# A change to a kernel

A Trainium2 kernel in raw Bass. Each change is traced through the code before it is run; then its result is given, and at the end why.

## The inputs

From the reference program:

~~~python
kernel_name = 'mk_macaron_d1_jaxref_r8_69a1c3'
~~~

The reference program's inputs, by name, type and shape:

~~~text
L0_attn_x: float32 [4, 1024, 128]
L0_attn_Wq: float32 [128, 128]
L0_attn_bq: float32 [128]
L0_attn_Wk: float32 [128, 128]
L0_attn_bk: float32 [128]
L0_attn_Wv: float32 [128, 128]
L0_attn_bv: float32 [128]
L0_attn_Wq2: float32 [128, 128]
L0_attn_bq2: float32 [128]
L0_attn_Wk2: float32 [128, 128]
L0_attn_bk2: float32 [128]
L0_attn_Wv2: float32 [128, 128]
L0_attn_bv2: float32 [128]
L0_attn_Wo: float32 [128, 128]
L0_attn_bo: float32 [128]
L0_attn_gamma: float32 [128]
L0_attn_beta: float32 [128]
L0_ffn_gate_w: float32 [8, 128]
L0_ffn_w1: float32 [8, 128, 512]
L0_ffn_b1: float32 [8, 512]
L0_ffn_w2: float32 [8, 512, 128]
L0_ffn_b2: float32 [8, 128]
~~~

## The kernel

This version passes the check below. Parts that the changes do not touch are left out, as marked.

~~~python
from contextlib import ExitStack
import concourse.bass as bass
from concourse import mybir
P = 128
B, L, D = 4, 1024, 128
E, F, TOPK = 8, 512, 2
H, DH = 16, 8
J = L // P
NC = TOPK * J
PB = 2
NQ = 2 * B // PB
NCP = PB * NC
PAIRS = PB * L * TOPK
FC = F // P
NT = (PAIRS - E) // P + E
SLOTS = NT * P
ET = PB * L // P
TURN = 4
NTP = NT + TURN
ROW = 2 * D + 8
PARTS = [(0, 8), (8, 20), (20, 32), (32, NT)]
CUTS = [lo - 3 for lo, _ in PARTS[1:]]
SEL = 256.0
XS = 16.0
EPS_FFN, EPS_ATTN_OUT, EPS_QK = 1e-5, 1e-3, 1e-6
ALU = mybir.AluOpType
ACT = mybir.ActivationFunctionType
AX = mybir.AxisListType.X
F32, F16, I32 = mybir.dt.float32, mybir.dt.float16, mybir.dt.int32
U32, U8, BF16 = mybir.dt.uint32, mybir.dt.uint8, mybir.dt.bfloat16
HALF = 2
RMAX = bass.bass_isa.ReduceOp.max
def macaron(nc, A_x, Wq, bq, Wk, bk, Wv, bv, Wq2, bq2, Wk2, bk2, Wv2, bv2, Wo, bo, gamma, beta,
            gate_w, w1, b1, w2, b2, out):
    with ExitStack() as ctx:
        def sb(name, shape, dt=F32):
            return ctx.enter_context(nc.sbuf_tensor(name, shape, dt))
        def ps(name, shape, dt=F32):
            return ctx.enter_context(nc.psum_tensor(name, shape, dt))
        def sem(name):
            return ctx.enter_context(nc.semaphore(name))
        s_w1_in = sem("w1_in")
        s_w2_in = sem("w2_in")
        s_w1_last_in = sem("w1_last_in")
        s_w1_less = sem("w1_less")
        s_b2_in = sem("b2_in")
        s_gate_in = sem("gate_in")
        s_wqkv_in = sem("wqkv_in")
        s_wqkv2_in = sem("wqkv2_in")
        s_wo_in = sem("wo_in")
        s_bcol_in = sem("bcol_in")
        s_brow_in = sem("brow_in")
        s_blank = sem("blank")
        s_consts = sem("consts")
        s_dve_order = sem("dve_order")
        s_absmax = sem("absmax")
        s_absmax_row = sem("absmax_row")
        s_largest = sem("largest")
        s_largest_all = sem("largest_all")
        s_scales = sem("scales")
        s_w1_hi = sem("w1_hi")
        s_w2_hi = sem("w2_hi")
        s_w1_lo = sem("w1_lo")
        s_w2_lo = sem("w2_lo")
        s_b2_hi = sem("b2_hi")
        s_b2_lo = sem("b2_lo")
        s_sel16 = sem("sel16")
        s_b2_zero = sem("b2_zero")
        s_gate_ps = sem("gate_ps")
        s_gate_sb = sem("gate_sb")
        s_wT_ps = sem("wT_ps")
        s_wT_sb = sem("wT_sb")
        s_wf_ps = sem("wf_ps")
        s_wf_sb = sem("wf_sb")
        s_bf_ps = sem("bf_ps")
        s_bf_sb = sem("bf_sb")
        s_route_stats = sem("route_stats")
        s_attn_stats = sem("attn_stats")
        s_xn = sem("xn")
        s_xhi = sem("xhi")
        s_xs_rows = sem("xs_rows")
        s_xnT_ps = sem("xnT_ps")
        s_xnT_sb = sem("xnT_sb")
        s_logits = sem("logits")
        s_zs = sem("zs")
        s_ez = sem("ez")
        s_e2 = sem("e2")
        s_z2 = sem("z2")
        s_tile_counts = sem("tile_counts")
        s_prefix = sem("prefix")
        s_eids = sem("eids")
        s_gates = sem("gates")
        s_gT_ps = sem("gT_ps")
        s_gT_sb = sem("gT_sb")
        s_b2_ps = sem("b2_ps")
        s_b2_added = sem("b2_added")
        s_pos = sem("pos")
        s_xT_ps = sem("xT_ps")
        s_xT_sb = sem("xT_sb")
        s_h_ps = sem("h_ps")
        s_h_hi = sem("h_hi")
        s_h_lo = sem("h_lo")
        s_y_ps = sem("y_ps")
        s_y_sb = sem("y_sb")
        s_added = sem("added")
        s_half_added = sem("half_added")
        s_ids = sem("ids")
        s_kept = sem("kept")
        s_comb = sem("comb")
        s_xa = [sem("xa_even"), sem("xa_odd")]
        s_xaT_ps = sem("xaT_ps")
        s_xaT_sb = sem("xaT_sb")
        s_v_ps = sem("v_ps")
        s_v_sb = sem("v_sb")
        s_q_ps = sem("q_ps")
        s_k_ps = sem("k_ps")
        s_eq = sem("eq")
        s_ek = sem("ek")
        s_fq = sem("fq")
        s_fk = sem("fk")
        s_s_ps = sem("s_ps")
        s_s_sb = sem("s_sb")
        s_o_ps = sem("o_ps")
        s_o_sb = sem("o_sb")
        s_oT_ps = sem("oT_ps")
        s_oT_sb = sem("oT_sb")
        s_res_ps = sem("res_ps")
        s_wo_ps = sem("wo_ps")
        s_yn = sem("yn")
        s_x2 = sem("x2")
        s_beta = sem("beta")
        s_out_stored = sem("out_stored")
        s_xn = [sem("xn_even"), sem("xn_odd")]
        s_xnT_sb = [sem("xnT_sb_even"), sem("xnT_sb_odd")]
        x_in = [sem(f"x_in{b}") for b in range(B)]
        blanked = [sem(f"blanked{q}") for q in range(NQ)]
        scattered = [[sem(f"scattered{q}{k}") for k in range(PB)] for q in range(NQ)]
        gathered = [sem(f"gathered{i}") for i in range(2)]
        rest_gathered = [sem(f"rest_gathered{i}") for i in range(2)]
        slots_in = [sem(f"slots_in{k}") for k in range(len(PARTS))]
        y_out = [sem(f"y_out{k}") for k in range(len(PARTS))]
        xs_dram = [nc.dram_tensor(f"xs_dram{q}", [SLOTS, ROW], F16).ap() for q in range(NQ)]
        y_dram = [nc.dram_tensor(f"y_dram{q}", [PAIRS + SLOTS, D], F32).ap() for q in range(NQ)]
# ... lines 144 to 183 left out
        st = sb("st", [P, B * J, 6])
        lnw = sb("lnw", [P, 8, B * J])
        lni = sb("lni", [P, B * J], I32)
        xn = sb("xn", [P, 2, J, D])
# ... lines 188 to 213 left out
        LB = [ps(f"LB{i}", [P, 512]) for i in range(4)]
# ... lines 215 to 217 left out
        def grid(a):
            return a.rearrange("p (i j d) -> p i j d", i=2, j=J)
        class Attention:
            def __init__(self, wide, columns, banks, m):
                self.qk = wide[0]
                self.tmp = wide[1]
                self.xaT, self.vT = columns[:, 0:L], columns[:, L:2 * L]
                self.bank = banks
                self.exps = xn[:, m]
                self.sbd, self.qks, self.rq = sbd[:, m], qks[:, m], rq[:, m]
            def tiles(self, i):
                return self.bank[i].rearrange("p (j d) -> p j d", j=4)
        numbers = xs[:].bitcast(I32)[:, :, D:D + 1]
# ... lines 231 to 233 left out
        AT = [Attention((grid(wraw2[:, NC * D:]), grid(wraw[:, 2 * L:])), wraw[:, 0:2 * L], [LB[i][:] for i in range(4)], 0),
              Attention((later_rows, grid(yg[1].rearrange("p c d -> p (c d)"))),
                        yall[:].rearrange("p t d -> p (t d)")[:, 0:2 * L], [hp[0][:], hp[1][:], yp[:], xTp[:].bitcast(F32)], 1)]
        def xnT(q):
            return [xnT_even[:], yg[1].rearrange("p c d -> p (c d)")[:, 0:L] if q < 2 else AT[1 - q % 2].vT]
        w1_last = yall[:].rearrange("p t d -> p (t d)")[:, 0:E * F]
        one_hi, one_lo = xs[:, :, D - 1:D], xs[:, :, 2 * D - 1:2 * D]
        def route_banks(q):
            even = AT[0].bank[0:2]
            return ([even, AT[1].bank[0:2]], LB[2], LB[1 if q == 1 else 3]) if q < NQ - 1 else ([even, AT[0].bank[2:4]], LB[0], LB[1])
        def loads(i):
            return [(0, J)] if i < 2 * B - PB else [(0, J // 2), (J // 2, J)]
        def pairs_place(i):
            return yall[:, NC:2 * NC, :] if i == 3 else yg[i % PB]
        def xb(b):
            return x[:, b * J:(b + 1) * J, :]
        PLAN = [("S", 0), ("N", 0), ("S", 1), ("X", 0), ("N", 1), ("K", 0), ("X", 1), ("W",), ("K", 1), ("L",), ("C", 0), ("C", 1),
                ("I", 0), ("M", 0), ("S", 2), ("N", 2), ("X", 2), ("T", 1), ("A", 1), ("K", 2), ("I", 1), ("M", 1),
                ("S", 3), ("N", 3), ("C", 2), ("C", 3), ("F",)]
        EARLY = 12
        ADD_AT = {1: 9, 3: 21}
        INPUT_AT = 33
        nth = [1, 2, 4, 3]
        SPLIT_BY_DVE = 1
        TURN_AT, COPY_AT, LOGITS_AT, CHOOSE_AT = 1, 3, 5, 9
        def batches(q):
            return [q % 2 * PB, q % 2 * PB + 1]
        def attentions(h):
            return sorted(batches(h), key=lambda b: nth[b])
        def steps(engine, first, turn, step, cuts, n=2):
            first()
            step(0, 0)
            starts = sorted({1, *cuts})
            for start, end in zip(starts, starts[1:] + [NT - 2]):
                for before in cuts.get(start, []):
                    before()
                if start < end:
                    with engine.Fori(start, end - n + 1, n) as t:
                        turn(t, n)
            turn(NT - 2, 2)
        def beyond(t):
            return isinstance(t, int) and t >= NT
        block = ctx.enter_context(nc.Block())
        @block.sync
        def _(sp):
            def load_x(b):
                sp.dma_start(xb(b), A_x[b].rearrange("(p j) h -> p j h", j=J)).then_inc(x_in[b], 16)
# ... lines 281 to 291 left out
            def blank(q):
                sp.dma_start(xs_dram[q].rearrange("(p t) c -> p t c", t=NT), xsort[:]).then_inc(blanked[q], 16)
# ... lines 294 to 309 left out
            def load_slots(q):
                for landed in scattered[q]:
                    sp.wait_ge(landed, 16 * NC)
                if q == 0:
                    for k in range(NQ - 1):
                        sp.wait_ge(blanked[k], 16)
                src = xs_dram[q].rearrange("(p t) c -> p t c", t=NT)
                for k, (lo, hi) in enumerate(PARTS):
                    if q:
                        sp.wait_ge(s_xT_ps, NT * (q - 1) + hi)
                        sp.wait_ge(s_kept, q)
                    sp.dma_start(xsort[:, lo:hi, :], src[:, lo:hi, :]).then_inc(slots_in[k], 16)
            def load_y(i):
                q, k = i // PB, i % PB
                for (lo, hi), done in zip(PARTS, y_out):
                    sp.wait_ge(done, 16 * (hi - lo) * (q + 1))
                src = y_dram[q][k * L * TOPK:(k + 1) * L * TOPK, :].rearrange("(p c) d -> p c d", c=NC)
                for (lo, hi), done in zip(loads(i), (gathered, rest_gathered)):
                    pairs = slice(lo * TOPK, hi * TOPK)
                    sp.dma_start(pairs_place(i)[:, pairs, :], src[:, pairs, :]).then_inc(done[k], 16)
            def store_x(b, lo=0, hi=J):
                sp.dma_start(out[b].rearrange("(p j) h -> p j h", j=J)[:, lo:hi, :], xb(b)[:, lo:hi, :]).then_inc(s_out_stored, 16)
# ... lines 332 to 339 left out
            load_slots(2)
            sp.wait_ge(s_x2, 4)
            load_slots(3)
            load_y(4)
# ... lines 344 to 360 left out
            def order(ins):
                nonlocal n
                n += 1
                ins.then_inc(s_consts, 1)
                pool.wait_ge(s_consts, n)
# ... lines 366 to 388 left out
            def less_last():
                pool.wait_ge(s_w1_in, 32)
                pool.wait_ge(s_w1_last_in, 16)
                g.tensor_tensor(wraw[0:D - 1, :], wraw[0:D - 1, :], w1_last[0:D - 1, :], ALU.subtract).then_inc(s_w1_less, 1)
            def ones_again(q):
                nonlocal n_ids
                lo, hi = batches(q)[0] * J, (batches(q)[1] + 1) * J
                g.memset(one_hi[:, lo:hi], XS).then_inc(s_ids, 1)
                g.memset(one_lo[:, lo:hi], 0.0).then_inc(s_ids, 1)
                n_ids += 2
            def split_rows(q):
                for k, b in enumerate(batches(q)):
                    pool.wait_ge(s_xhi, PB * q + k + 1)
                    dst = xs[:, b * J:(b + 1) * J, :]
                    g.tensor_tensor(dst[:, :, D:2 * D - 1], xn[:, k, :, 0:D - 1], dst[:, :, 0:D - 1], ALU.subtract).then_inc(s_xs_rows, 1)
            def number(q, k, choice):
                nonlocal n_ids
                n_ids += 1
                b = batches(q)[k]
                g.iota(numbers[:, b * J:(b + 1) * J, :], [[TOPK, J]], base=k * L * TOPK + choice, channel_multiplier=NC)\
                    .then_inc(s_ids, 1)
                pool.wait_ge(s_ids, n_ids)
            def scatter_rows(q, k, choice):
                b = batches(q)[k]
                for j in range(J):
                    c = (k * TOPK + choice) * J + j
                    g.indirect_dma_start(
                        out=xs_dram[q], out_offset=bass.IndirectOffsetOnAxis(ap=rows[:, q, c:c + 1], axis=0),
                        in_=xs[:, b * J + j, :], in_offset=None).then_inc(scattered[q][k], 16)
# ... lines 418 to 432 left out
            def keep_numbers(q):
                for landed in slots_in:
                    pool.wait_ge(landed, 16 * (q + 1))
                g.tensor_copy(kept_numbers[:, q, :].unsqueeze(2), slot_numbers).then_inc(s_kept, 1)
                pool.wait_ge(s_kept, q + 1)
            def scatter_results(q, start=0, end=NT):
                for (lo, hi), done in zip(PARTS, y_out):
                    for t in range(max(lo, start), min(hi, end)):
                        pool.wait_ge(s_y_sb, q * NT + t + 1)
                        g.indirect_dma_start(
                            out=y_dram[q], out_offset=bass.IndirectOffsetOnAxis(ap=kept_numbers[:, q, t:t + 1], axis=0),
                            in_=yall[:, t, :], in_offset=None).then_inc(done, 16)
            def beta_added(b):
                pool.wait_ge(s_brow_in, 16 * 5)
                pool.wait_ge(s_xa[b % 2], b // PB + 1)
                g.tensor_tensor(xb(b), xb(b), brow[:, 4, :].unsqueeze(1).broadcast_to([P, J, D]), ALU.add).then_inc(s_beta, 1)
# ... lines 449 to 471 left out
        def _(pe):
            mm, tr = nc.tensor.matmul, nc.tensor.transpose
            word = pe.alloc_register("experts_of_tiles")
            def setup():
                pe.wait_ge(s_consts, 10)
                pe.wait_ge(s_gate_in, 16)
                tr(LB[0][:, 0:E], gate_sb[:], ident[0:E, 0:E]).then_inc(s_gate_ps, 1)
            def fold():
                pe.wait_ge(s_wqkv_in, 16 * 3)
                for i in range(3):
                    last = tr(LB[1][:, i * D:(i + 1) * D], wq_sb[:, i, :], ident[:])
                last.then_inc(s_wT_ps, 1)
                pe.wait_ge(s_wT_sb, 1)
                pe.wait_ge(s_wqkv2_in, 16 * 3)
                for i in range(3):
                    last = mm(LB[1][:, i * D:(i + 1) * D], wqT[:, i, :], wq2_sb[:, i, :], start=True, stop=True)
                last.then_inc(s_wf_ps, 1)
            def fold_biases():
                pe.wait_ge(s_bcol_in, 16 * 4)
                for i in range(2):
                    mm(LB[3][:, i * D:(i + 1) * D], bcol[:, i:i + 1].broadcast_to([P, P]), wq2_sb[:, i, :], start=True, stop=True)
                mm(LB[3][:, 2 * D:2 * D + 1], wq2_sb[:, 2, :], bcol[:, 2:3], start=True, stop=True).then_inc(s_bf_ps, 1)
            def largest():
                pe.wait_ge(s_absmax, 1)
                pe.wait_ge(s_zs, 1)
                tr(LB[2][0:3, 0:P], amax[:], ident[:]).then_inc(s_absmax_row, 1)
                pe.wait_ge(s_largest, 1)
                mm(LB[2][:, 0:3], amax_row[:].broadcast_to([3, P]), ident[0:3, 0:3], start=True, stop=True).then_inc(s_largest_all, 1)
            def weights_ready():
                fold()
                largest()
                pe.wait_ge(s_eids, 1)
                fold_biases()
            def turn_rows(q):
                if q >= 2:
                    pe.wait_ge(s_x2, PB * (q - 1))
                else:
                    pe.wait_ge(s_gate_sb, 1)
                for p in (1, 0):
                    pe.wait_ge(s_xn[p], q + 1)
                    for j in range(J):
                        last = tr(route_banks(q)[0][p][j // 4][:, (j % 4) * P:(j % 4 + 1) * P], xn[:, p, j, :], ident[:])
                    last.then_inc(s_xnT_ps, 1)
            def logits(q):
                if q == 1:
                    pe.wait_ge(s_zs, 1)
                for p in (0, 1) if q == 0 else (1, 0):
                    b = batches(q)[p]
                    pe.wait_ge(s_xnT_sb[p], q + 1)
                    for j in range(J):
                        last = mm(route_banks(q)[1][:, (b * J + j) * E:(b * J + j + 1) * E], xnT(q)[p][:, j * P:(j + 1) * P], gateT[:],
                                  start=True, stop=True)
                    last.then_inc(s_logits, 1)
            def choose(q):
                if q == 1:
                    pe.wait_ge(s_wf_sb, 1)
                pe.wait_ge(s_tile_counts, q + 1)
                for k, lhs in enumerate((tri, ones)):
                    last = mm(route_banks(q)[2][:, k * E:(k + 1) * E], lhs[:], incl[:, :, NCP - 1], start=True, stop=True)
                last.then_inc(s_prefix, 1)
            def ffn(i):
                g0 = i * NT
                slots = xsort[:].rearrange("p t c -> p (t c)")
                def fetch(t):
                    pe.reg_load(word, eids[0:1, bass.ds(t + g0, 1)])
                def experts(n):
                    w = pe.snap(word)
                    return [pe.snap((w // E ** k if k else w) % E) for k in range(n)]
                def slot_rows(t):
                    return [slots[:, bass.ds(t * ROW + k * D, D)] for k in range(2)]
                def weights(table, e):
                    pick = sel_bytes[:, bass.ds(e * (P * HALF), P * HALF)].bitcast(F16)
                    return pick, [[table[:, bass.ds(e * (2 * F * HALF) + (part * F + c * P) * HALF, P * HALF)].bitcast(F16)
                                   for part in range(2)] for c in range(FC)]
                def address(aps, stationary):
                    for ap in aps:
                        pe.lower_ap(ap, for_matmul_weights=stationary)
                def turn(t, src):
                    for k in range(2):
                        last = tr(xTp[:, k * P:(k + 1) * P], src[k], ident16[:])
                    last.then_inc(s_xT_ps, 1)
                def up(t, p, w, src):
                    pe.wait_ge(s_xT_sb, t + (g0 + 1))
                    hi, lo = xT[:, p, 0:P], xT[:, p, P:2 * P]
                    for c, (wh, wl) in enumerate(w):
                        o = hp[p][:, c * P:(c + 1) * P]
                        mm(o, wh, hi, start=True, stop=False)
                        mm(o, wh, lo, start=False, stop=False)
                        last = mm(o, wl, hi, start=False, stop=True)
                        if c == 0 and not beyond(t + 1):
                            turn(t + 1, src)
                    last.then_inc(s_h_ps, 1)
                def down(t, p, pick, w):
                    if isinstance(t, int) and t == 0:
                        pe.wait_ge(s_h_hi, g0 + 1)
                    else:
                        pe.wait_ge(s_y_sb, t + g0)
                    for c, (wh, wl) in enumerate(w):
                        for part in (wh, wl):
                            mm(yp[:, 0:D], hh[:, p, c * P:(c + 1) * P], part, start=(c == 0 and part is wh), stop=False)
                    mm(yp[:, 0:D], pick, b2s[:], start=False, stop=False)
                    pe.wait_ge(s_h_lo, t + (g0 + 1))
                    for c, (wh, wl) in enumerate(w):
                        last = mm(yp[:, 0:D], hl[:, p, c * P:(c + 1) * P], wh, start=False, stop=(c == FC - 1))
                    last.then_inc(s_y_ps, 1)
                def one_step(t, p, e_now, e_next):
                    if not beyond(t + 1):
                        _, w1e = weights(w1_bytes, e_next)
                        address([part for chunk in w1e for part in chunk], True)
                    src = slot_rows(t + 2) if not beyond(t + 2) else []
                    address(src, True)
                    if not beyond(t + 1):
                        up(t + 1, 1 - p, w1e, src)
                    pick, w2e = weights(w2_bytes, e_now)
                    address([part for chunk in w2e for part in chunk], False)
                    address([pick], True)
                    down(t, p, pick, w2e)
                def step(t, p):
                    e = experts(2)
                    fetch(t + 1)
                    one_step(t, p, e[0], e[1])
                def turn_of(t, n):
                    e = experts(n + 1)
                    for k in range(n):
                        if k == 1 and not beyond(t + n):
                            fetch(t + n)
                        one_step(t + k, (1 + k) % 2, e[k], e[k + 1])
                def part_landed(k):
                    pe.wait_ge(slots_in[k], 16 * (i + 1))
                def first():
                    pe.wait_ge(s_eids, i + 1)
                    if i == 0:
                        pe.wait_ge(s_w1_hi, 1)
                        pe.wait_ge(s_w1_lo, 1)
                        pe.wait_ge(s_sel16, 1)
                    part_landed(0)
                    if i == 2:
                        pe.wait_ge(s_yn, B)
                    turn(0, slot_rows(0))
                    fetch(0)
                    up(0, 0, weights(w1_bytes, experts(1)[0])[1], slot_rows(1))
                    if i == 0:
                        pe.wait_ge(s_w2_hi, 1)
                        pe.wait_ge(s_b2_lo, 1)
                        pe.wait_ge(s_w2_lo, 1)
                cuts = {t: [lambda k=k: part_landed(k)] for k, t in enumerate(CUTS, 1)}
                if i == 2:
                    cuts.setdefault(TURN_AT, []).append(lambda: turn_rows(i + 1))
                    cuts.setdefault(LOGITS_AT, []).append(lambda: logits(i + 1))
                    cuts.setdefault(CHOOSE_AT, []).append(lambda: choose(i + 1))
                steps(pe, first, turn_of, step, cuts, TURN)
            def tile(t, j):
                return t.bank[j // 4][:, (j % 4) * P:(j % 4 + 1) * P]
            def attention_input(bs):
                for b in bs:
                    t = AT[b % 2]
                    pe.wait_ge(s_xa[b % 2], b // PB + 1)
                    for j in range(J):
                        last = tr(tile(t, j), t.tmp[:, 0, j, :], ident[:])
                    last.then_inc(s_xaT_ps, 1)
            def attend(bs):
                pe.wait_ge(s_wo_in, 16)
                def row(r):
                    return r.unsqueeze(1).broadcast_to([P, 4, D])
                def keys_and_queries(b, t):
                    pe.wait_ge(s_xaT_sb, nth[b])
                    if b == 2:
                        pe.wait_ge(s_pos, 3)
                    for i, bank, done in ((1, 2, s_k_ps), (0, 0, s_q_ps)):
                        for k in range(2):
                            mm(t.bank[bank + k], ones3[:], row(rows3[:, i, :]), start=True, stop=False)
                        for j in range(J):
                            last = mm(tile(t, 4 * bank + j), t.xaT[:, j * P:(j + 1) * P], wf[:, i, :], start=False, stop=(j % 4 == 3))
                        last.then_inc(done, 1)
                def states_and_values(b, t):
                    pe.wait_ge(s_fk, nth[b])
                    pe.wait_ge(s_fq, nth[b])
                    for j in range(J):
                        last = mm(t.bank[2][:, 0:P], t.qk[:, 1, j, :], t.qk[:, 0, j, :], start=(j == 0), stop=(j == J - 1))
                    last.then_inc(s_s_ps, 1)
                    for k in range(2):
                        last = mm(t.bank[k], wf[:, 2, :], t.xaT[:, k * 512:(k + 1) * 512], start=True, stop=True)
                    last.then_inc(s_v_ps, 1)
                def heads(b, t):
                    pe.wait_ge(s_s_sb, nth[b])
                    pe.wait_ge(s_v_sb, nth[b])
                    for j in range(J):
                        last = mm(tile(t, j), t.vT[:, j * P:(j + 1) * P], t.sbd, start=True, stop=True)
                    last.then_inc(s_o_ps, 1)
                def residual(b, t):
                    for k in range(2):
                        mm(t.bank[2 + k], ones3[:], row(rows3[:, 2, :]), start=True, stop=False)
                    for j in range(J):
                        last = mm(tile(t, J + j), t.xaT[:, j * P:(j + 1) * P], ident[:], start=False, stop=False)
                    last.then_inc(s_res_ps, 1)
                def head_columns(b, t):
                    pe.wait_ge(s_o_sb, nth[b])
                    for j in range(J):
                        last = tr(tile(t, j), t.tmp[:, 1, j, :], ident[:])
                    last.then_inc(s_oT_ps, 1)
                def output(b, t):
                    pe.wait_ge(s_oT_sb, nth[b])
                    for j in range(J):
                        last = mm(tile(t, J + j), t.xaT[:, j * P:(j + 1) * P], wo_sb[:], start=False, stop=(j % 4 == 3))
                    last.then_inc(s_wo_ps, 1)
                first, second = [(b, AT[b % 2]) for b in bs]
                for b in (first, second):
                    keys_and_queries(*b)
                for b in (first, second):
                    states_and_values(*b)
                heads(*first)
                heads(*second)
                for b in (first, second):
                    residual(*b)
                    head_columns(*b)
                output(*first)
                output(*second)
            setup()
            for job in PLAN:
# ... lines 691 to 705 left out
        def _(act):
            a = nc.scalar.activation
            def setup():
                act.wait_ge(s_gate_ps, 1)
                a(gateT[:], LB[0][:, 0:E], ACT.Copy, scale=1.0 / XS).then_inc(s_gate_sb, 1)
            def fold():
                act.wait_ge(s_wT_ps, 1)
                a(wqT[:].rearrange("p i d -> p (i d)"), LB[1][:, 0:3 * D], ACT.Copy).then_inc(s_wT_sb, 1)
                act.wait_ge(s_wf_ps, 1)
                a(wf[:].rearrange("p i d -> p (i d)"), LB[1][:, 0:3 * D], ACT.Copy).then_inc(s_wf_sb, 1)
            def split_weights():
                act.wait_ge(s_scales, 1)
                a(w1s.rearrange("p (e k f) -> p e k f", e=E, k=2)[:, :, 0, :], wraw[:].rearrange("p (e f) -> p e f", e=E),
                  ACT.Copy, scale=scl[:, 0:1]).then_inc(s_w1_hi, 1)
                a(b2s[0:E, :], b2raw[0:E, :], ACT.Copy, scale=scl[0:E, 12:13])
                a(b2h[32:40, :], b2raw[32:40, :], ACT.Copy, scale=scl[32:40, 12:13]).then_inc(s_b2_hi, 1)
                a(w2s.rearrange("p (e k f) -> p e k f", e=E, k=2)[:, :, 0, :], wraw2[:].rearrange("p (e f) -> p e f", e=E),
                  ACT.Copy, scale=scl[:, 1:2]).then_inc(s_w2_hi, 1)
            def normalise(dst, src, lo, last_sem, m=J):
                for j in range(m):
                    last = a(dst[:, j, :], src[:, j, :], ACT.Identity, scale=lnw[:, 5, lo + j:lo + j + 1],
                             bias=lnw[:, 6, lo + j:lo + j + 1])
                if last_sem is not None:
                    last.then_inc(last_sem, 1)
            def evacuate(dst, banks, sem):
                for k in range(2):
                    last = a(dst[:, k * 512:(k + 1) * 512], banks[k][:, :], ACT.Copy)
                last.then_inc(sem, 1)
            def normal_rows(q):
                b, odd = batches(q)
                act.wait_ge(s_route_stats, q + 1)
                if q:
                    act.wait_ge(s_xnT_ps, PB * q)
                    act.wait_ge(s_xs_rows, PB * q - 1)
                normalise(xn[:, 0], xb(b), b * J, s_xn[0])
                high_rows(q, b)
            def turned_rows(q):
                b, odd = batches(q)
                act.wait_ge(s_xnT_ps, PB * (q + 1))
                if q:
                    act.wait_ge(s_logits, PB * q - 1)
                evacuate(xnT(q)[0], AT[0].bank, s_xnT_sb[0])
                high_rows(q, odd)
            def choose(q):
                b, odd = batches(q)
                act.wait_ge(s_zs, q + 1)
                lo, hi = b * J, (odd + 1) * J
                a(zl[:, 1, lo:hi, :], zl[:, 0, lo:hi, :], ACT.Exp).then_inc(s_ez, 1)
                act.wait_ge(s_z2, q + 1)
                a(small[:, 3, lo:hi], small[:, 2, lo:hi], ACT.Exp).then_inc(s_e2, 1)
            def high_rows(q, b):
                act.wait_ge(s_xn[b % 2], q + 1)
                if q >= 2:
                    act.wait_ge(scattered[q - 2][b % 2], 16 * NC)
                a(xs[:, b * J:(b + 1) * J, 0:D - 1], xn[:, b % 2, :, 0:D - 1], ACT.Copy).then_inc(s_xhi, 1)
            def ffn(i):
                g0 = i * NT
                results = yall[:].rearrange("p t c -> p (t c)")
                def high(t, p):
                    act.wait_ge(s_h_ps, t + (g0 + 1))
                    a(hh[:, p, :], hp[p][:], ACT.Relu).then_inc(s_h_hi, 1)
                def part_free(k):
                    if i:
                        act.wait_ge(y_out[k], 16 * (PARTS[k][1] - PARTS[k][0]) * i)
                def result(t):
                    act.wait_ge(s_y_ps, t + (g0 + 1))
                    if isinstance(t, int) and t == 0:
                        part_free(0)
                    a(results[:, bass.ds(t * D, D)], yp[:, 0:D], ACT.Copy, scale=scl[:, 3:4]).then_inc(s_y_sb, 1)
                def step(t, p):
                    if not beyond(t + 1):
                        high(t + 1, 1 - p)
                    result(t)
                def two_steps(t):
                    step(t, 1)
                    step(t + 1, 0)
                cuts = {t: [lambda k=k: part_free(k)] for k, t in enumerate(CUTS, 1)}
                if i == 2:
                    cuts.setdefault(COPY_AT, []).append(lambda: turned_rows(i + 1))
                    cuts.setdefault(CHOOSE_AT, []).append(lambda: choose(i + 1))
                if i == 1:
                    b = attentions(0)[0]
                    for k in range(2):
                        cuts.setdefault(INPUT_AT + 2 * k, []).append(lambda k=k: attention_rows(b, k))
                steps(act, lambda: high(0, 0), lambda t, n: two_steps(t), step, cuts)
            def attention_rows(b, k):
                act.wait_ge(s_attn_stats, b // PB * 2 + 1)
                half = slice(4 * k, 4 * k + 4)
                normalise(AT[b % 2].tmp[:, 0, half], xb(b)[:, half, :], b * J + 4 * k, s_xa[b % 2] if k else None, 4)
            def attention_input(bs):
                def columns(b, t):
                    act.wait_ge(s_xaT_ps, nth[b])
                    if b % 2:
                        for (lo, hi), done in zip(PARTS, y_out):
                            act.wait_ge(done, 16 * (hi - lo) * PB)
                    evacuate(t.xaT, t.bank, s_xaT_sb)
                first, second = [(b, AT[b % 2]) for b in bs]
                columns(*first)
                columns(*second)
            def attend(bs):
                if bs[0]:
                    act.wait_ge(s_xs_rows, PB * 3)
                def exponentials(b, t, ready, bank, done):
                    act.wait_ge(ready, nth[b])
                    for k in range(2):
                        last = a(t.exps.rearrange("p j d -> p (j d)")[:, k * 512:(k + 1) * 512], t.bank[bank + k], ACT.Exp, bias=minus1[:])
                    last.then_inc(done, 1)
                def of_keys(b, t):
                    exponentials(b, t, s_k_ps, 2, s_ek)
                def of_queries(b, t):
                    act.wait_ge(s_fk, nth[b])
                    exponentials(b, t, s_q_ps, 0, s_eq)
                def values(b, t):
                    act.wait_ge(s_v_ps, nth[b])
                    for k in range(2):
                        last = a(t.vT[:, k * 512:(k + 1) * 512], t.bank[k], ACT.Identity, bias=bvcol[:])
                    last.then_inc(s_v_sb, 1)
                def head_columns(b, t):
                    act.wait_ge(s_oT_ps, nth[b])
                    act.wait_ge(s_res_ps, nth[b])
                    evacuate(t.xaT, t.bank, s_oT_sb)
                def outputs(b, t):
                    act.wait_ge(s_attn_stats, b // PB * 2 + 2)
                    for k in range(2):
                        normalise(t.tmp[:, 1, 4 * k:4 * k + 4, :], t.tiles(2 + k), b * J + 4 * k, s_yn if k else None, 4)
                first, second = [(b, AT[b % 2]) for b in bs]
                for step in (of_keys, of_queries):
                    step(*first)
                    step(*second)
                for step in (values, head_columns, outputs):
                    step(*first)
                    step(*second)
            setup()
            for job in PLAN:
                if job[0] == "N":
                    normal_rows(job[1])
                elif job[0] == "X":
                    turned_rows(job[1])
                elif job[0] == "A":
                    for b in attentions(job[1]):
                        for k in range(2):
                            attention_rows(b, k)
                elif job[0] == "I":
                    attention_input(attentions(job[1]))
                elif job[0] == "K":
                    choose(job[1])
                elif job[0] == "W":
                    fold()
                    split_weights()
                elif job[0] == "C":
                    ffn(job[1])
                elif job[0] == "M":
                    act.wait_ge(s_bf_sb, 1)
                    attend(attentions(job[1]))
        @block.vector
        def _(dve):
            v = nc.vector
            n = 0
            def link(ins):
                nonlocal n
                n += 1
                ins.then_inc(s_dve_order, 1)
                dve.wait_ge(s_dve_order, n)
            def setup():
                v.memset(minus1[:], -1.0)
                v.memset(b2s[:].bitcast(U32), 0)
                v.memset(rows3[:].bitcast(U32), 0)
                v.memset(ones3[:], 1.0)
            def power(src, dst, by):
                link(v.tensor_scalar(scl[:, src:src + 1], scl[:, src:src + 1], 1e-15, 1e15, ALU.max, ALU.min))
                bits = scl[:].bitcast(U32)
                link(v.tensor_scalar(bits[:, src:src + 1], bits[:, src:src + 1], 0x7F800000, 0x7F800000,
                                     ALU.bitwise_and, ALU.bitwise_xor))
                link(v.tensor_scalar(scl[:, dst:dst + 1], scl[:, src:src + 1], by, None, ALU.mult))
            def split_weights():
                link(v.memset(amax[:], 0.0))
# ... lines 882 to 898 left out
            def low_parts():
                def low(dst, raw, scale, high, done):
                    v.scalar_tensor_tensor(dst, raw, scale, high, ALU.mult, ALU.subtract).then_inc(done, 1)
                def by_expert(t, k):
                    return t.rearrange("p (e k f) -> p e k f", e=E, k=2)[:, :, k, :]
                dve.wait_ge(s_w1_hi, 1)
                low(by_expert(w1s, 1), wraw[:].rearrange("p (e f) -> p e f", e=E), scl[:, 0:1], by_expert(w1s, 0), s_w1_lo)
                dve.wait_ge(s_b2_hi, 1)
                low(b2s[32:40, :], b2raw[32:40, :], scl[32:40, 12:13], b2h[32:40, :], s_b2_lo)
                dve.wait_ge(s_w2_hi, 1)
                low(by_expert(w2s, 1), wraw2[:].rearrange("p (e f) -> p e f", e=E), scl[:, 1:2], by_expert(w2s, 0), s_w2_lo)
            def statistics(rows, lo, m, eps, done, tile=lambda: None, times=1.0):
                for j in range(m):
                    last = v.bn_stats(st[:, lo + j, :], rows(j))
                    if j % 8 == 7:
                        tile()
                link(last)
                W = [lnw[:, k, lo:lo + m] for k in range(8)]
                me, qe, mo, qo = (st[:, lo:lo + m, k] for k in (1, 2, 4, 5))
                v.tensor_tensor(W[1], qe, qo, ALU.add)
                v.tensor_tensor(W[2], me, mo, ALU.add)
                link(v.tensor_tensor(W[0], me, mo, ALU.subtract))
                link(v.scalar_tensor_tensor(W[0], W[0], float(D // 4), W[0], ALU.mult, ALU.mult))
                link(v.tensor_tensor(W[0], W[0], W[1], ALU.add))
                link(v.tensor_scalar(W[0], W[0], 1.0 / (D * times ** 2), eps / times ** 2, ALU.mult, ALU.add))
                tile()
                ib = lni[:, lo:lo + m]
                link(v.tensor_scalar(ib, W[0].bitcast(I32), 1, None, ALU.logical_shift_right))
                link(v.tensor_scalar(W[5].bitcast(I32), ib, -1.0, float(0x5F3759DF), ALU.mult, ALU.add))
                for _ in range(3):
                    link(v.scalar_tensor_tensor(W[3], W[5], -0.5, W[5], ALU.mult, ALU.mult))
                    link(v.tensor_tensor(W[3], W[3], W[0], ALU.mult))
                    link(v.scalar_tensor_tensor(W[5], W[3], 1.5, W[5], ALU.add, ALU.mult))
                    tile()
                v.scalar_tensor_tensor(W[6], W[2], -0.5, W[5], ALU.mult, ALU.mult).then_inc(done, 1)
            def rowsplit(i, b):
                dve.wait_ge(s_xhi, i + 1)
                dst = xs[:, b * J:(b + 1) * J, :]
                v.tensor_tensor(dst[:, :, D:2 * D - 1], xn[:, b % 2, :, 0:D - 1], dst[:, :, 0:D - 1], ALU.subtract).then_inc(s_xs_rows, 1)
            def row_statistics(q):
                b, odd = batches(q)
                lo = b * J
                if q < 2:
                    for k in (b, odd):
                        dve.wait_ge(x_in[k], 16)
                statistics(lambda j: x[:, lo + j, :], lo, PB * J, EPS_FFN, s_route_stats, times=XS)
            def normal_rows(q):
                b, odd = batches(q)
                i = PB * q + 1
                dve.wait_ge(s_route_stats, q + 1)
                if q:
                    dve.wait_ge(s_xs_rows, i - 1)
                for j in range(J):
                    c = odd * J + j
                    last = v.tensor_scalar(xn[:, 1, j, :], x[:, c, :], lnw[:, 5, c:c + 1], lnw[:, 6, c:c + 1], ALU.mult, ALU.add)
                last.then_inc(s_xn[1], 1)
            def turned_rows(q):
                b, odd = batches(q)
                i = PB * q + 1
                dve.wait_ge(s_xnT_ps, PB * q + 1)
                if q:
                    dve.wait_ge(s_logits, i - 1)
                for k in range(2):
                    last = v.tensor_copy(xnT(q)[1][:, k * 512:(k + 1) * 512], route_banks(q)[0][1][k])
                last.then_inc(s_xnT_sb[1], 1)
                if q == SPLIT_BY_DVE:
                    rowsplit(i - 1, b)
                    rowsplit(i, odd)
            def choose(q, tile=lambda: None):
# ... lines 968 to 971 left out
                def grid(a):
                    return a.rearrange("p (b j) -> p b j", b=PB)
                def over(a):
                    return a.unsqueeze(2).broadcast_to([P, m, E])
                def mask(k):
                    return masks[:].rearrange("p e (b k j) -> p k b j e", b=PB, k=TOPK)[:, k]
                def by_batch(a):
                    return a.rearrange("p (b j) e -> p b j e", b=PB)
                Z, EZ, T = (zl[:, k, lo:hi, :] for k in range(3))
# ... lines 981 to 986 left out
                def first_of(eqm, k):
                    link(v.tensor_tensor(eqm, eqm, rev[:].unsqueeze(1).broadcast_to([P, m, E]), ALU.mult))
                    link(v.tensor_reduce(c1, eqm, AX, ALU.max))
                    link(v.tensor_tensor(mask(k), by_batch(eqm), grid(c1).unsqueeze(3).broadcast_to([P, PB, J, E]), ALU.is_equal))
# ... lines 991 to 1006 left out
                C = [cnt[:, k, :] for k in range(5)]
# ... lines 1008 to 1022 left out
                def horner(dst, src, k):
                    return v.scalar_tensor_tensor(dst, src, float(E), eidf[:, k:NT + k], ALU.mult, ALU.add)
# ... lines 1025 to 1038 left out
                link(v.reciprocal(rs, s1))
                gates = g12[:, PB * q:PB * (q + 1), :]
                v.tensor_scalar(gates[:, :, 0:J], grid(rs), 0.5, None, ALU.mult)
                dve.wait_ge(s_e2, q + 1)
                v.scalar_tensor_tensor(gates[:, :, J:NC], grid(rs), 0.5, grid(e2), ALU.mult, ALU.mult)
            def ffn(i):
                g0 = i * NT
                def columns(t, p):
                    dve.wait_ge(s_xT_ps, t + (g0 + 1))
                    v.tensor_copy(xT[:, p, :], xTp[:, 0:2 * P]).then_inc(s_xT_sb, 1)
                def low(t, p):
                    dve.wait_ge(s_h_hi, t + (g0 + 1))
                    v.scalar_tensor_tensor(hl[:, p, :], hp[p][:], 0.0, hh[:, p, :], ALU.max, ALU.subtract).then_inc(s_h_lo, 1)
                def first():
                    columns(0, 0)
                    columns(1, 1)
                    low(0, 0)
                def step(t, p):
                    if not beyond(t + 2):
                        columns(t + 2, p)
                    if not beyond(t + 1):
                        low(t + 1, 1 - p)
                def two_steps(t):
                    step(t, 1)
                    step(t + 1, 0)
                def add(j, k):
                    for b in range(PB):
                        xt = x_flat[:, bass.ds(j * D + b * J * D, D)]
                        yt = yg[b].rearrange("p c d -> p (c d)")[:, bass.ds(j * (TOPK * D) + k * D, D)]
                        last = v.scalar_tensor_tensor(xt, yt, g12[:, i // 2 * B + b, bass.ds(j + k * J, 1)], xt, ALU.mult, ALU.add)
                    return last
                def range_of(start, end):
                    with dve.Fori(start, end - 1, 2) as t:
                        two_steps(t)
                first()
                step(0, 0)
                t = 1
                def tile():
                    nonlocal t
                    step(t, t % 2)
                    t += 1
                if i == 0:
                    fold_biases(tile)
                    range_of(t, NT - 2)
                elif i == 2:
# ... lines 1084 to 1091 left out
                    range_of(t, NT - 2)
                else:
                    range_of(1, ADD_AT[i])
                    for b in range(PB):
                        dve.wait_ge(gathered[b], 16 * (i // 2 * PB + 1))
                    with dve.Fori(0, J) as j:
                        add(j, 0).then_inc(s_half_added, 1)
                        step(j * 2 + ADD_AT[i], 1)
                        dve.wait_ge(s_half_added, j + (i // 2 * J + 1))
                        add(j, 1).then_inc(s_added, 1)
                        step(j * 2 + (ADD_AT[i] + 1), 0)
                    t = ADD_AT[i] + PB * J
                    if i == 1:
                        dve.wait_ge(s_added, J)
                        statistics(lambda j: x[:, j, :], 0, PB * J, EPS_FFN, s_attn_stats, tile)
                        b = attentions(0)[1]
                        dve.wait_ge(s_attn_stats, 1)
                        for j in range(J):
                            c = b * J + j
                            last = v.tensor_scalar(AT[1].tmp[:, 0, j, :], x[:, c, :], lnw[:, 5, c:c + 1], lnw[:, 6, c:c + 1],
                                                   ALU.mult, ALU.add)
                            if j % 4 == 3:
# ... lines 1114 to 1129 left out
                            last = v.scalar_tensor_tensor(xb(b)[:, j, :], pairs_place(i)[:, j * TOPK + k, :], g12[:, i, c:c + 1],
                                                          xb(b)[:, j, :], ALU.mult, ALU.add)
                        if k == 0:
                            link(last)
                    last.then_inc(s_comb, 1)
                    n_sums += 1
                dve.wait_ge(s_comb, n_sums)
            def input_statistics(h):
                statistics(lambda j: x[:, PB * J * h + j, :], PB * J * h, PB * J, EPS_FFN, s_attn_stats)
            def attend(bs):
                for landed in scattered[1]:
                    dve.wait_ge(landed, 16 * NC)
                def features(b, t, i, ready, bank, done):
                    dve.wait_ge(ready, nth[b])
                    for k in range(2):
                        last = v.scalar_tensor_tensor(t.qk[:, i, 4 * k:4 * k + 4, :], t.exps[:, 4 * k:4 * k + 4, :], 1.0,
                                                      t.tiles(bank + k), ALU.min, ALU.max)
                    last.then_inc(done, 1)
                def dots(b, t):
                    dve.wait_ge(s_fq, nth[b])
                    dve.wait_ge(s_fk, nth[b])
                    link(v.tensor_tensor(t.tmp[:, 1], t.qk[:, 0], t.qk[:, 1], ALU.mult))
                    link(v.tensor_reduce(t.qks, t.tmp[:, 1].rearrange("p j (h e) -> p j h e", e=DH), AX, ALU.add))
                    link(v.tensor_scalar(t.qks, t.qks, EPS_QK, None, ALU.add))
                    link(v.reciprocal(t.rq, t.qks))
                def states(b, t):
                    dve.wait_ge(s_s_ps, nth[b])
                    v.tensor_tensor(t.sbd, t.bank[2][:, 0:P], headmask[:], ALU.mult).then_inc(s_s_sb, 1)
                gammab = brow[:, 3, :].unsqueeze(1).broadcast_to([P, J, D])
                def heads(b, t):
                    dve.wait_ge(s_o_ps, nth[b])
                    for k in range(2):
                        last = v.tensor_tensor(t.tmp[:, 1, 4 * k:4 * k + 4, :].rearrange("p j (h e) -> p (j h) e", e=DH),
                                               t.bank[k].rearrange("p (g e) -> p g e", e=DH),
                                               t.rq[:, 4 * k:4 * k + 4, :].rearrange("p j h -> p (j h)").unsqueeze(2)
                                               .broadcast_to([P, 4 * H, DH]), ALU.mult)
                    last.then_inc(s_o_sb, 1)
                def outputs():
                    for b in bs:
                        dve.wait_ge(s_wo_ps, nth[b])
                    lo = batches(bs[0] // PB)[0] * J
                    statistics(lambda j: AT[j // J].tiles(2 + j % J // 4)[:, j % 4, :], lo, PB * J, EPS_ATTN_OUT, s_attn_stats)
                def residual(b, t):
                    dve.wait_ge(s_yn, nth[b])
                    link(v.tensor_tensor(t.tmp[:, 1], t.tmp[:, 1], gammab, ALU.mult))
                    dve.wait_ge(s_beta, nth[b])
                    v.tensor_tensor(xb(b), xb(b), t.tmp[:, 1], ALU.add).then_inc(s_x2, 1)
                    dve.wait_ge(s_x2, nth[b])
                first, second = [(b, AT[b % 2]) for b in bs]
                for b in (first, second):
                    features(*b, 1, s_ek, 2, s_fk)
                features(*first, 0, s_eq, 0, s_fq)
                dots(*first)
                features(*second, 0, s_eq, 0, s_fq)
                states(*first)
                dots(*second)
                states(*second)
                heads(*first)
                heads(*second)
                if bs[0] == 0:
                    combine(2)
                outputs()
                if bs[0] == 0:
                    combine(3)
                residual(*first)
                residual(*second)
            def fold_biases(tile):
                dve.wait_ge(s_brow_in, 16 * 5)
                dve.wait_ge(s_bf_ps, 1)
                v.tensor_tensor(bvcol[:], LB[3][:, 2 * D:2 * D + 1], bcol[:, 3:4], ALU.add)
                link(v.scalar_tensor_tensor(rowrest[:, 0:2, :], LB[3][:, 0:2 * D].rearrange("p (i d) -> p i d", i=2), 1.0,
                                            brow[:, 0:2, :], ALU.add, ALU.add))
                tile()
                link(v.tensor_copy(rowrest[:, 2, :], brow[:, 2, :]))
                for r in (0, 32, 64):
                    link(v.tensor_copy(rowpart[:], rowrest[:]))
                    v.tensor_copy(rows3[r:r + 1], rowpart[r:r + 1])
                    tile()
                    link(v.tensor_tensor(rowrest[:], rowrest[:], rowpart[:], ALU.subtract))
                v.tensor_copy(rows3[64:65], rowpart[64:65]).then_inc(s_bf_sb, 1)
            setup()
            for job in PLAN:
                if job[0] == "N":
                    normal_rows(job[1])
                elif job[0] == "X":
                    turned_rows(job[1])
                elif job[0] == "S":
# ... lines 1217 to 1232 left out
def kernel(**inputs):
# ... lines 1234 to 1242 left out
    for name in names:
        a = _np.ascontiguousarray(inputs[name])
        arrays[f"in_{name}_dram"] = a
        args.append(nc.dram_tensor(f"in_{name}_dram", a.shape, _mybir.dt.from_np(a.dtype), kind="ExternalInput").ap())
    args.append(nc.dram_tensor("out_dram", (B, L, D), _mybir.dt.float32, kind="ExternalOutput").ap())
# ... lines 1248 to 1251 left out
~~~

## The check

Each version is built for the chip and then run in the instruction-level simulator with its race detector on. The run must end, and the outputs must be finite and agree with the reference within bounds. A version can fail by a data race, a semaphore race, a deadlock, NaN or inf, wrong values, a read of memory that it has not written, or a refusal by the build. The simulator fills memory that was never written with NaN and refuses most reads of bytes that still belong to an earlier tile.

## Change 1, to the kernel above

~~~diff
--- before.py
+++ after.py
@@ -65,7 +65,6 @@
         s_b2_hi = sem("b2_hi")
         s_b2_lo = sem("b2_lo")
         s_sel16 = sem("sel16")
-        s_b2_zero = sem("b2_zero")
         s_gate_ps = sem("gate_ps")
         s_gate_sb = sem("gate_sb")
         s_wT_ps = sem("wT_ps")
@@ -89,11 +88,6 @@
         s_tile_counts = sem("tile_counts")
         s_prefix = sem("prefix")
         s_eids = sem("eids")
-        s_gates = sem("gates")
-        s_gT_ps = sem("gT_ps")
-        s_gT_sb = sem("gT_sb")
-        s_b2_ps = sem("b2_ps")
-        s_b2_added = sem("b2_added")
         s_pos = sem("pos")
         s_xT_ps = sem("xT_ps")
         s_xT_sb = sem("xT_sb")
@@ -606,7 +600,8 @@
                         pe.wait_ge(s_sel16, 1)
                     part_landed(0)
                     if i == 2:
-                        pe.wait_ge(s_yn, B)
+                        pe.wait_ge(s_yn, B - 1)
+                        pe.wait_ge(s_x2, B - 1)
                     turn(0, slot_rows(0))
                     fetch(0)
                     up(0, 0, weights(w1_bytes, experts(1)[0])[1], slot_rows(1))
@@ -832,9 +827,12 @@
                 for step in (of_keys, of_queries):
                     step(*first)
                     step(*second)
-                for step in (values, head_columns, outputs):
+                for step in (values, head_columns):
                     step(*first)
                     step(*second)
+                if bs[0] == 0:
+                    outputs(*first)
+                outputs(*second)
             setup()
             for job in PLAN:
                 if job[0] == "N":
@@ -1170,7 +1168,15 @@
                     lo = batches(bs[0] // PB)[0] * J
                     statistics(lambda j: AT[j // J].tiles(2 + j % J // 4)[:, j % 4, :], lo, PB * J, EPS_ATTN_OUT, s_attn_stats)
                 def residual(b, t):
-                    dve.wait_ge(s_yn, nth[b])
+                    if b == 3:
+                        dve.wait_ge(s_attn_stats, b // PB * 2 + 2)
+                        for j in range(J):
+                            c = b * J + j
+                            last = v.tensor_scalar(t.tmp[:, 1, j, :], t.tiles(2 + j // 4)[:, j % 4, :], lnw[:, 5, c:c + 1],
+                                                   lnw[:, 6, c:c + 1], ALU.mult, ALU.add)
+                        link(last)
+                    else:
+                        dve.wait_ge(s_yn, b + 1)
                     link(v.tensor_tensor(t.tmp[:, 1], t.tmp[:, 1], gammab, ALU.mult))
                     dve.wait_ge(s_beta, nth[b])
                     v.tensor_tensor(xb(b), xb(b), t.tmp[:, 1], ALU.add).then_inc(s_x2, 1)
~~~

### Trace

1. The hunks, in order.
 - `s_b2_zero` is no longer created.
 - `s_gates`, `s_gT_ps`, `s_gT_sb`, `s_b2_ps`, `s_b2_added` are no longer created.
 - PE, `ffn(2)` `first()`: the wait `s_yn >= 4` becomes `s_yn >= 3` plus `s_x2 >= 3`. It guards the writes to `xTp`, `hp`, `yp`.
 - ACT `attend`: `outputs(*first)` runs only when `bs[0] == 0`; `outputs(*second)` always runs. It touches `s_yn`, `t.tmp[:, 1]`, PSUM banks 2 and 3 of each `AT`.
 - DVE `residual`: for `b == 3`, eight `tensor_scalar` read PSUM and `lnw` and write `t.tmp[:, 1]`; the other batches wait `s_yn >= b + 1`.

2. Removed names. Does any line still use them? DVE `setup()` writes `b2s`, `rows3`, `minus1`, `ones3` with no `s_b2_zero`. The printed end of `choose` writes `gates` with no increment. PE `down` adds b2 through `mm(yp[:, 0:D], pick, b2s[:], ...)`, so there is no transposed-gate pass in the printed code. Parts of `choose`, `combine`, `ffn`, `kernel`, `scatter` and `split_weights` are left out and are not guessed at. No printed line uses a removed name.

3. Which batch is first? `nth = [1, 2, 4, 3]`. `attentions(0)` sorts 0, 1 by 1, 2, giving [0, 1]. `attentions(1)` sorts 2, 3 by 4, 3, giving [3, 2]. So in ("M", 0) `bs[0] == 0` and ACT does outputs of 0, then 1. In ("M", 1) `bs[0]` is 3, so ACT skips 3 and does 2. DVE takes over exactly `b == 3`. Each batch is normalised once.

4. Counts of `s_yn`. Increments come from `s_yn if k else None`, one per batch: batch 0 gives 1, batch 1 gives 2, batch 2 gives 3. The DVE waits are 1 for b=0, 2 for b=1 and 3 for b=2. Using `nth[2]` = 4 would have hung, but the diff replaces it with `b + 1`. PE waits 3 = B - 1. All are reached, by a single incrementing engine in order. No other printed wait names `s_yn`.

5. Counts of `s_attn_stats`. In `ffn(1)` statistics gives 1; `outputs()` of half 0 gives 2; `input_statistics(1)` gives 3, which `attention_rows` for batches 2 and 3 waits for; `outputs()` of half 1 gives 4. The new DVE wait for b=3 is `3 // 2 * 2 + 2` = 4, and DVE has issued that increment in `outputs()` just before. It cannot block. It also covers `W[6]`, the last unlinked write of `statistics`; `W[5]` was linked.

6. Indices of the new instructions. `outputs()` runs with lo = 16 and m = 16; `AT[j // J]` puts batch 2 (AT[0]) in columns 16 to 23 and batch 3 (AT[1]) in 24 to 31. The new `c = b * J + j` is 24 for j=0, 28 for j=4, 31 for j=7. `t.tiles(2 + j // 4)[:, j % 4, :]` is bank 2 for j = 0..3 and bank 3 for j = 4..7, as PE wrote them through `tile(t, J + j)`. The formula src * `lnw[5]` + `lnw[6]` equals ACT's Identity with scale and bias. Values agree.

7. Legality. One PSUM tensor input, two [P, 1] fp32 scalars in SBUF, fp32 output in SBUF. The Trainium skill allows VectorE at most one tensor input from PSUM and asks two pointer scalars to share a dtype; both hold. All operands start at partition 0.

8. Is the PSUM data ready, and does another engine use the banks? `outputs()` waited `s_wo_ps` at 3 and 4, so PE finished `output` of both batches. AT[1] banks 2 and 3 are `yp` and `xTp`. Meanwhile ACT may read AT[0] banks 2 and 3, which are `LB[2]` and `LB[3]`. These are other banks, so ACT and DVE do not meet. The next PE writer of `xTp` is `turn(0, ...)` in `ffn(2)`, which waits `s_x2 >= 3`.

9. Is `s_x2 >= 3` really batch 3? `s_x2` is incremented by batch 0 (1), batch 1 (2), then `residual(*first)` = batch 3 (3), then batch 2 (4). The increment for 3 follows the linked `tensor_scalar`s. So all DVE reads of `yp` and `xTp` end before `turn`. ACT's last reads of `hp` as AT[1] banks 0 and 1 were in `head_columns`, and `s_oT_sb` ordered PE after those; `s_yn >= 3` covers batch 2 on `LB`. `turn_rows(3)` writes AT[0] banks 0 and 1 only after `s_x2 >= 4`. No bank conflict remains.

10. `t.tmp[:, 1]` of AT[1] lies in `yg[1]`. Earlier readers are PE's `tr(tile(t, j), t.tmp[:, 1, j, :], ident[:])`; PE matmuls complete in program order, and DVE waited for the later `s_wo_ps`. Earlier writers in ("M", 1) are DVE's own. Within DVE, does the multiply by `gammab` see the eight tiles? The Trainium skill warns that same-engine read-after-write needs a semaphore; `link(last)` gives it for the last, and the strictly in-order queue covers the earlier seven, as in `statistics`. The sync queue waits `s_x2 >= 4` before `load_y(4)`, so refilling `yg` comes later.

11. Reuse of `lnw` columns 16 to 31. ("S", 3) computes `statistics` with lo = `batches(3)[0] * J` = 16 and overwrites the same columns. ACT's reads for batch 2 end at `s_yn` = 3, which DVE awaits in `residual(*second)`. Batch 3's reads are now DVE's own and linked. Closed.

12. ACT moves ahead sooner: after `outputs` of batch 2 it enters `normal_rows(3)` and waits `s_route_stats >= 4`, which DVE raises only after both residuals. It writes nothing that batch 3 still needs.

13. Does the new PE wait close a cycle? `s_x2` = 3 needs `s_beta >= 3`, a GpSimd step, whose job order is left out. Could GpSimd first need `ffn(2)`? DVE must finish ("M", 1), including that same `s_beta` wait, before its `columns(0, 0)` of `ffn(2)`; PE's `up` needs `s_xT_sb` from it. So no `ffn(2)` result could precede `s_beta` before the change either. Only `s_xT_ps` for tile 0 came earlier, and its printed waiter, `load_slots(3)`, stands behind `s_x2 >= 4`. No cycle appears.

14. Weighing. Counts, indices, operands and reuse all close. The riskiest new access is DVE's read of `yp` and `xTp` against PE's `turn(0, slot_rows(0))`; `pe.wait_ge(s_x2, B - 1)` closes it. What remains is a left-out use of a removed name or of `s_yn`, with nothing printed to suggest one. The forecast is a pass.

Verdict before the run: it passes the check (chance of passing: 92 in 100).

### Result

The version passed the check.

## Why change 1 passed

A near version failed with a semaphore race:

~~~text
SemaphoreRace: DVE (I-10728) waits for semaphore $182 yn >= 3, which can be met by DVE (I-10726) (incremented it to 3) and also by Activation (I-9312) (incremented it to 4): on hardware the wait may pass after either.
~~~

From that version to this one:

~~~diff
--- before.py
+++ after.py
@@ -601,5 +601,6 @@
                     part_landed(0)
                     if i == 2:
-                        pe.wait_ge(s_yn, B)
+                        pe.wait_ge(s_yn, B - 1)
+                        pe.wait_ge(s_x2, B - 1)
                     turn(0, slot_rows(0))
                     fetch(0)
@@ -1174,6 +1175,7 @@
                             last = v.tensor_scalar(t.tmp[:, 1, j, :], t.tiles(2 + j // 4)[:, j % 4, :], lnw[:, 5, c:c + 1],
                                                    lnw[:, 6, c:c + 1], ALU.mult, ALU.add)
-                        last.then_inc(s_yn, 1)
-                    dve.wait_ge(s_yn, nth[b])
+                        link(last)
+                    else:
+                        dve.wait_ge(s_yn, b + 1)
                     link(v.tensor_tensor(t.tmp[:, 1], t.tmp[:, 1], gammab, ALU.mult))
                     dve.wait_ge(s_beta, nth[b])
~~~

The place most easily broken is `s_yn` once batch 3's normalisation moves from ACT to DVE. In the near version DVE ended its loop with `last.then_inc(s_yn, 1)` and waited `s_yn >= nth[b]`, which is 3 for batch 3. ACT still increments `s_yn` for batch 2, and nothing makes that increment follow DVE's. The message names this pair: the wait for 3 "can be met by DVE (I-10726)" and "also by Activation (I-9312)". The rule behind the message: a wait is refused when an increment that it did not count can also meet it in place of one that it counted, and is ordered neither after the wait nor after the increments that it counted.

In this version `link(last)` puts DVE's own ordering on `s_dve_order`, so every printed increment of `s_yn` comes from ACT: batch 0 gives 1, batch 1 gives 2, batch 2 gives 3. `dve.wait_ge(s_yn, b + 1)` asks exactly 1, 2 and 3, each met by one increment.

The total is then 3, so PE's wait becomes `s_yn >= B - 1`. That count no longer covers DVE's reads of AT[1] banks 2 and 3, which are `yp` and `xTp`. `pe.wait_ge(s_x2, B - 1)` covers them, because the third `s_x2` increment is batch 3's and follows those reads.

The trace in hindsight. The forecast was right. Steps 4 and 9 decided it: step 4 finds "a single incrementing engine in order", the property the near version lacked, and step 9 ties `s_x2` = 3 to batch 3's end, before `turn(0, slot_rows(0))` writes `xTp`. Recounted: `attentions(1)` is [3, 2], `s_yn` ends at 3, the statistics wait is 4, columns are 24 to 31. Two steps are incomplete, without harm to the forecast. Step 9 names only AT[0] banks 0 and 1 for `turn_rows(3)`, but `route_banks(3)` gives it banks 2 and 3 as well, which ACT reads for batch 2; the same wait for `s_x2 >= 4` covers them, since batch 2's residual first waits `s_yn >= 3`. Step 13 calls `load_slots(3)` the printed waiter of `s_xT_ps`, but DVE's `columns` waits on it too, and stands behind both residuals. Step 2 rested on left-out lines for the removed semaphores, and step 13 on the unprinted GpSimd job order; the pass settles both for the simulator: no removed name is still used and no deadlock arises. Step 10's reliance on the in-order queue for the seven earlier tiles is accepted by the simulator; on a chip it is not run.

To carry over. When one batch's work moves to another engine, check, for each wait on a semaphore it counted on, that every increment the wait does not count is ordered after the wait or after the increments it counts, and that every wait on the old total is recounted and replaced where it also guarded a buffer.
